# A change to a kernel

A Trainium2 kernel in raw Bass. Each change is traced through the code before it is run; then its result is given, and at the end why.

## The inputs

From the reference program:

~~~python
kernel_name = 'mk_flamingo_gated_d4_seqx_r8_e3a90e'
~~~

The reference program's inputs, by name, type and shape:

~~~text
x: float32 [8, 128, 256]
ctx_2048: float32 [8, 128, 256]
mask_BxS2_ik0: int32 [8, 128]
g_xattn: float32 [4]
g_ffn: float32 [4]
L0_xattn_Wq: float32 [128, 128]
L0_xattn_bq: float32 [128]
L0_xattn_Wk: float32 [128, 128]
L0_xattn_bk: float32 [128]
L0_xattn_Wv: float32 [128, 128]
L0_xattn_bv: float32 [128]
L0_xattn_Wo: float32 [128, 128]
L0_xattn_bo: float32 [128]
L0_ffn_w_gate: float32 [256, 8]
L0_ffn_w1: float32 [8, 256, 1024]
L0_ffn_w2: float32 [8, 1024, 256]
L1_xattn_gamma: float32 []
L1_ffn_gate_w: float32 [704, 256]
L1_ffn_up_w: float32 [704, 256]
L1_ffn_down_w: float32 [256, 704]
L1_ffn_gate_s: float32 [704]
L1_ffn_up_s: float32 [704]
L1_ffn_down_s: float32 [256]
L2_xattn_Wq: float32 [256, 256]
L2_xattn_bq: float32 [256]
L2_xattn_Wk: float32 [256, 256]
L2_xattn_bk: float32 [256]
L2_xattn_Wv: float32 [256, 256]
L2_xattn_bv: float32 [256]
L2_xattn_Wo: float32 [256, 256]
L2_xattn_bo: float32 [256]
L2_xattn_ln_gamma: float32 [256]
L2_xattn_ln_beta: float32 [256]
L2_xattn_residual_scale: float32 []
L2_ffn_centroids: float32 [16, 256]
L2_ffn_gate_bias: float32 [16]
L2_ffn_wg_s: float32 [256, 256]
L2_ffn_wu_s: float32 [256, 256]
L2_ffn_wd_s: float32 [256, 256]
L2_ffn_wg: float32 [16, 256, 128]
L2_ffn_wu: float32 [16, 256, 128]
L2_ffn_wd: float32 [16, 128, 256]
L3_xattn_Wq: float32 [256, 256]
L3_xattn_bq: float32 [256]
L3_xattn_Wkv: float32 [256, 512]
L3_xattn_bkv: float32 [512]
L3_xattn_Wp: float32 [256, 256]
L3_xattn_bp: float32 [256]
L3_ffn_Wr: float32 [256, 4]
L3_ffn_br: float32 [4]
L3_ffn_Wg: float32 [4, 256, 1024]
L3_ffn_Wu: float32 [4, 256, 1024]
L3_ffn_Wd: float32 [4, 1024, 256]
~~~

## The kernel

This version passes the check below. Parts that the changes do not touch are left out, as marked.

~~~python
from contextlib import ExitStack
import concourse.bass as bass
from concourse import mybir
F32 = mybir.dt.float32
BF16 = mybir.dt.bfloat16
FP16 = mybir.dt.float16
I32 = mybir.dt.int32
U32 = mybir.dt.uint32
ALU = mybir.AluOpType
ACT = mybir.ActivationFunctionType
AX = mybir.AxisListType
class Layer:
    def __init__(self, layer=None, H=None, d=None, U=None, nb=None, TC=None, T=None, NC=None,
                 has_max=None, G=None, halves=None, parts=None, rows=None, lows=None):
        self.layer, self.H, self.d, self.U, self.nb, self.TC, self.T, self.NC = layer, H, d, U, nb, TC, T, NC
        self.has_max, self.G, self.halves = has_max, G, halves
        self.parts, self.rows, self.lows = parts, rows, lows
class Blk:
    def __init__(self, widths=None, item=None, off=None, F=None):
        self.widths, self.item, self.off, self.F = widths, item, off, F
# ... lines 21 to 23 left out
class Record:
    def __init__(self, kind=None, kind_of=None, A=None, u=None, b=None, i=None, g=None, c=None,
                 j=None, tc=None, h=None, k=None, m=None, n=None, o=None, p=None, s=None, q=None,
                 sg=None, clip=None, un=None, item=None, free=None, stats=None, last_P=None,
# ... lines 28 to 32 left out
        self.kind, self.kind_of, self.A, self.u, self.b, self.i, self.g, self.c = kind, kind_of, A, u, b, i, g, c
        self.j, self.tc, self.h, self.k, self.m, self.n, self.o, self.p = j, tc, h, k, m, n, o, p
        self.s, self.q, self.sg, self.clip, self.un, self.item, self.free, self.stats = s, q, sg, clip, un, item, free, stats
        self.last_P, self.last_S, self.neg, self.layer, self.xn, self.lm, self.first, self.blk = last_P, last_S, neg, layer, xn, lm, first, blk
        self.tg, self.ch, self.width, self.h_free, self.last_T, self.last_m, self.done_before, self.m_prev = tg, ch, width, h_free, last_T, last_m, done_before, m_prev
        self.m_prev2, self.m_last_norm, self.prev_m, self.clip3, self.exp_i, self.after, self.x_after, self.m_x = m_prev2, m_last_norm, prev_m, clip3, exp_i, after, x_after, m_x
        self.m_v, self.m_t, self.o_of, self.packed, self.packed_before = m_v, m_t, o_of, packed, packed_before
        self.b0 = b0
P = 128
NB = 8
D = 256
# ... lines 44 to 53 left out
SLOTW = 6144
BANKS = 3
TILES2 = 2 * NB + 15
# ... lines 57 to 62 left out
CONST = [("ident", 128), ("before", 128), ("ones", 128), ("desc", 16), ("base", 8), ("trash", 8),
         ("mhalf", 1), ("sumsel", 32), ("tiles", 32), ("zero", 1)]
def offsets(items):
    at, out = 0, {}
    for name, n in items:
        out[name] = (at, at + n)
        at += n
    return out, at
# ... lines 71 to 77 stand in the diff
    if layer == 1:
        return [Blk(widths=[128] * 5 + [64], item=8, off=0, F=704)]
    return [Blk(widths=[128] * 2, item=9, off=0, F=256)]
def merge(*streams):
    order = []
    for k, (thunks, start, end) in enumerate(streams):
        for i, thunk in enumerate(thunks):
# ... lines 85 to 87 left out
TIMES = [
    dict(front=0.339, store=0.638, packs=0.799, max=1.019, max_end=1.768, neg=1.872, body=2.312, end=3.927, start=0.37, span=1.018, max_first=1.418),
    dict(front=0.315, store=0.667, packs=1.343, max=1.871, max_end=2.607, neg=2.791, body=3.334, end=5.361, start=0.069, span=0.983, max_first=1.89),
    dict(front=0.498, store=0.58, packs=0.683, body=1.604, end=3.227, start=0.084, span=1.053),
    dict(front=0.077, fronts=[0.0, 0.01, 0.02, 0.03, 0.04, 0.058, 0.06, 0.079], store=0.294, packs=0.3, max=1.011, max_end=1.919, neg=2.006, body=1.639, end=3.415, start=0, span=1.008, max_first=1.026)]
def plan():
# ... lines 94 to 96 left out
    last = dict(onorm=None, norm={}, neg={}, out_y=None, quant_t=None)
# ... lines 98 to 103 left out
    def add(kind, **k):
        s = Record(kind=kind, **k)
        steps.append(s)
        return s
    def stats(b, after=None):
# ... lines 109 to 114 left out
    def wload(i):
        add("wload", item=i, free=item_free.get(i - 2))
    def eload(e, part):
        add("eload", i=e, j=part, free=item_free.get((e - 4, part)))
    def quant(r, scaled):
        s = add("quant", un=r, s=scaled, prev_m=last["quant_t"])
# ... lines 121 to 123 left out
        A = ATT[3]
# ... lines 125 to 154 left out
        def turn(c):
            return lambda: last_turn.append(add("vturn", c=c, m=take("M")).m)
        return [turn(c) for c in range(NB)] + [lambda: add("vstore", m=last_turn[-1])]
    def attention(A, later, before):
# ... lines 159 to 219 left out
        def maxes(r):
# ... lines 221 to 223 left out
            for part in range(A.parts):
                tiles = []
# ... lines 226 to 234 left out
                def turn(part=part):
                    last["neg"][r.neg[part]] = add("negmax", A=A, un=r, j=part, i=r.neg[part], m=take("M")).m
                out.append((tiles, split, turn))
            return out
        def body(r):
            tiles = [(g, c) for g in range(A.G) for c in range(A.NC)]
# ... lines 241 to 269 left out
            for i in range(len(tiles) + lag + 1):
                def f(i=i):
                    if i < len(tiles):
                        st(i)
                    if A.layer == 3 and 0 <= i - 1 < len(tiles):
                        rnd(i - 1)
                    k = i - lag
                    if 0 <= k - 1 < len(tiles) and tiles[k - 1][1] == A.NC - 1:
                        onorm(k - 1)
                    if 0 <= k < len(tiles):
                        pv(k)
                        r.o_of[tiles[k][0]] = r.o
                out.append(f)
            return out
        def finish(r):
            def ot(m):
                def f():
                    s = add("ot", A=A, un=r, c=m, m=take("M"), m_last_norm=r.m_last_norm, m_prev=last["out_y"])
                    r.m_t = (r.m_t or []) + [s.m]
                return f
            def oy(j):
                def f():
                    s = add("oy", A=A, un=r, j=j, m=take("M"))
                    last["out_y"] = s.m
# ... lines 294 to 307 left out
        at = TIMES[A.layer]
        streams = [([thunk], time, time) for thunk, time in before]
        for u in range(A.U):
            first, store, packs = front(u)
            if "fronts" in at:
                streams += [([thunk], u + t, u + t) for thunk, t in zip(first, at["fronts"])]
            else:
                streams += [(first, u, u + at["front"])]
            streams += [(store, u + at["store"], u + at["store"]),
                        (packs, u + at["packs"], u + at["packs"] + 0.02)]
            if A.layer == 0:
                streams += [([lambda r=units[u]: add("bias", un=r)], u + at["body"], u + at["body"])]
            if A.layer == 0 and u == 0:
# ... lines 321 to 326 stand in the diff
                for tiles, split, turn in maxes(units[u]):
                    begin += step
                    streams += [(tiles, begin - step, begin), ([split], begin, begin),
                                ([turn], begin + at["neg"] - at["max_end"], begin + at["neg"] - at["max_end"])]
            body_end = u + at["body"] + at["span"]
            batches = range(units[u].b0, units[u].b0 + A.nb)
            streams += [(body(units[u]), u + at["body"], body_end), (finish(units[u]), body_end + at["start"], u + at["end"]),
                        ([f for b in batches for f in later(b)], u + at["end"] + 0.1, u + at["end"] + 0.9)]
        merge(*streams)
    def turned(layer):
        def thunks(b):
            def f():
                add("xt", layer=layer, xn=normed(b), m=take("M"))
            def g():
                last["lm"] = add("xl", layer=layer, b=b, m=take("M"), m_prev=steps_m(b)).m
# ... lines 342 to 345 left out
    def route(layer, m):
        add("route", layer=layer, m=m, lm=last["lm"], exp_i=take("exp"))
# ... lines 348 to 393 left out
    def sorted_experts():
# ... lines 395 to 399 left out
        tiles = []
        def sx(t):
            tiles.append(Record(i=t, sg=[], g=[]))
            tiles[t].m_x = add("sx", i=t, m=take("M")).m
# ... lines 404 to 408 left out
        def sh(t, j):
            r = tiles[t]
            r.m = (r.m or []) + [add("sh", i=t, j=j, g=r.g[j], m=take("M"), m_prev=tiles[t - 2].s if t >= 2 else None).m]
        def sd(t):
            r = tiles[t]
            r.s = add("sd", i=t, un=r, s=take("M")).s
        add("sx_load", i=None)
        sx(0)
        for t in range(TILES3):
# ... lines 418 to 420 left out
            if t + 1 < TILES3:
                sx(t + 1)
# ... lines 423 to 432 left out
    def sorted_pairs():
        barrier()
        add("wload", item=11, free=None)
        add("w3load", item="w_at3")
# ... lines 437 to 440 left out
        add("t_load")
        tiles = {}
        def tx(t):
            tiles[t] = Record(i=t)
            tiles[t].m_x = add("tx", i=t, m=take("M")).m
        def tu(t):
            add("tu", i=t, un=tiles[t], m_x=tiles[t].m_x, n=take("T"), sg=take("sg"))
        def th(t):
            tiles[t].m = add("th", i=t, m=take("M")).m
        def td(t):
            tiles[t].s = add("td", i=t, un=tiles[t], m=tiles[t].m, s=take("M")).s
        for t in range(-2, TILES2 + 1):
            for part, i in ((tx, t + 2), (tu, t + 1), (th, t), (td, t - 1)):
                if 0 <= i < TILES2:
# ... lines 455 to 461 stand in the diff
            def f():
                add("combine2", b=b, m=shared)
                stats(b)
            return f
        return [(combine(b), 0.01 * b - 0.02 if b < 2 else 0.06 * b) for b in range(NB)]
    def dense(layer):
# ... lines 468 to 471 left out
        def down(work):
# ... lines 473 to 480 left out
            s_last[0] = item_free[blk.item] = s.n
            if tg == 1:
                if layer == 1:
                    wload(9)
                    wload(10)
        xt_last = [s.m for s in steps if s.kind == "xt"][-1]
        for blk in blocks:
            for tg in range(2):
                h = hcount
                hcount += 1
                for ch, width in enumerate(blk.widths):
# ... lines 492 to 498 left out
    before = []
    for i, A in enumerate(ATT):
        attention(A, turned(A.layer), before)
        before = (moe_capacity, lambda: dense(1), sorted_pairs, sorted_experts)[i]()
    return steps
def flamingo(nc, t, out):
# ... lines 505 to 508 left out
    for s in steps:
        if s.kind == "negmax":
            neg_count[s.i % 2] += 16 * s.A.lows
# ... lines 512 to 515 left out
    with ExitStack() as ctx:
# ... lines 517 to 520 left out
        def sem(name):
            return ctx.enter_context(nc.semaphore(name))
# ... lines 523 to 530 left out
        whole = sb("whole", [P, SLOTW + 17408 + NB * D])
        w0 = whole[:, 0:SLOTW]
        arena = whole[:, SLOTW:SLOTW + 17408]
        ctx_s = whole[:, SLOTW + 17408:].rearrange("p (b n) -> p b n", b=NB)
        QP = arena[:, 0:6144].bitcast(BF16).rearrange("p (r n) -> p r n", r=3)
        KP = arena[:, 6144:14336].bitcast(BF16)
        VA = arena[:, 14336:17408].rearrange("p (r w e) -> p r w e", r=3, e=EW)
        VQ = arena[:, 14336:16384].bitcast(FP16).rearrange("p (w e) -> p w e", e=EW)
        VQ_made = arena[:, 0:2048].bitcast(FP16).rearrange("p (w e) -> p w e", e=EW)
        VU = arena[:, 16384:16640].bitcast(FP16).rearrange("p (h e) -> p h e", e=EW)
        VU_made = arena[:, 2048:2304].bitcast(FP16)
        VU_sum = arena[:, 2304:2816]
        minus = arena[:, 16640:16768].bitcast(FP16)
        Hb = arena[:, 0:8192].rearrange("p (r c n) -> p r c n", r=2, c=8)
# ... lines 545 to 551 stand in the diff
                     [SLOTW + 14336, SLOTW + 15360, SLOTW + 16384, SLOTW + 7168]]
        def expert(e, word, n):
            at = EXPERT_AT[e % 4][word // 1024] + word % 1024
            return whole[:, at:at + n]
        Pt = sb("Pt", [P, 3, 1024])
# ... lines 557 to 575 left out
        rows = sb("rows", [P, row_n])
# ... lines 577 to 601 left out
        lg = sb("lg", [P, NB, 16])
        r8 = sb("r8", [P, 6, NB])
        idx = sb("idx", [P, 2, NB], I32)
# ... lines 605 to 607 left out
        ra, rb, rc, oh, cm = [Pt[:, 2, 128 * i:128 * (i + 1)].rearrange("p (b e) -> p b e", b=NB)
# ... lines 609 to 613 left out
        sx = xn[:, 0:4, :]
# ... lines 615 to 621 left out
        more = whole[:, SLOTW + 17408:]
        xd = nc.dram_tensor("scr_sorted", [TILES2 * P, D], F32).ap()
        sod = nc.dram_tensor("scr_sorted_out", [TILES2 * P, D], F32).ap()
# ... lines 625 to 630 left out
        def row(name):
            return rows[:, row_at[name][0]:row_at[name][1]]
        def col(name, j=0, n=P):
            return cols[0:n, col_at[name][0] + j:col_at[name][0] + j + 1]
        def const(name):
            return cst[:, cst_at[name][0]:cst_at[name][1]]
        first_in = sem("first_in")
        const_in = sem("const_in")
# ... lines 639 to 644 stand in the diff
        earlier_in = sem("earlier_in")
        ctx_in = sem("ctx_in")
        w3_in = sem("w3_in")
        var_ready = sem("var_ready")
        rstd_ready = sem("rstd_ready")
        xn_ready = sem("xn_ready")
        bank_ready, bank_used = ring("bank_ready"), ring("bank_used")
# ... lines 652 to 684 left out
        eo_out = pair("eo_out")
        gathered = [sem(f"gathered{b}") for b in range(NB)]
        combined = sem("combined")
        sorted_in = [sem(f"sorted_in{i}") for i in range(4)]
        sorted_out = [sem(f"sorted_out{i}") for i in range(4)]
# ... lines 690 to 695 stand in the diff
        experts_in = sem("experts_in")
        hidden3 = sem("hidden3")
        combined3 = sem("combined3")
        out_done = sem("out_done")
# ... lines 700 to 703 left out
        def uses2(i):
            return (TILES2 - 1 - i) // 4 + 1
        def turn(eng, ready, n):
            eng.wait_ge(ready[n % len(ready)], n // len(ready) + 1)
        def free(eng, used, n):
# ... lines 709 to 720 left out
        def scratch(tiles, A, g):
            if A.halves == 2:
                return tiles[g % 2]
            return tiles[g % 2].rearrange("c p n -> (c p) n")[0:3 * P, :].rearrange("(c p) n -> c p n", p=P)
# ... lines 725 to 735 left out
        def _(sp):
# ... lines 737 to 742 left out
            sp.dma_start(rows[:, :], t["rows"].partition_broadcast(P)).then_inc(const_in, 16)
# ... lines 744 to 747 left out
            for s in steps:
                if s.kind == "barrier":
                    sp.wait_ge(rstd_ready, s.stats)
                elif s.kind == "attn_begin":
                    A = s.A
                    if A.has_max:
                        for r in range(4 if A.layer == 3 else 3):
                            sp.dma_start(KP[A.rows:A.rows + A.lows, 4096 * r:4096 * (r + 1)], t["ones3"][0:A.lows, :]
# ... lines 756 to 761 left out
                elif s.kind == "w3load":
                    sp.dma_start(w_at2[:, :, :, :], t[s.item]).then_inc(w3_in, 16)
                    if s.item == "w_at2":
                        sp.dma_start(earlier, t["earlier"]).then_inc(earlier_in, 16)
                        sp.dma_start(powers, t["powers"]).then_inc(earlier_in, 16)
                elif s.kind == "wload":
                    i, slot = s.item, s.item % 2
                    if s.free is not None:
                        turn(sp, bank_ready, s.free)
                    if i == 11:
# ... lines 772 to 781 stand in the diff
                        sp.wait_ge(v3_stored, 32)
# ... lines 783 to 792 stand in the diff
                elif s.kind == "loads":
                    i = s.i
                    if i < 8:
                        e, q = i // 4, i % 4
                        sp.dma_start(expert(e, q * 1024, 1024), t[f"w{e}"][:, q * 1024:(q + 1) * 1024]
# ... lines 798 to 802 left out
                    else:
                        r0, r1 = (i - 10) * NT, min((i - 9) * NT, TILES2 * P)
                        sp.dma_start(xd[r0:r1, :], t["zeros"][0:r1 - r0, :]).then_inc(zero_in, 16)
                elif s.kind == "eload":
                    if s.free is not None:
                        turn(sp, bank_ready if s.j else T_ready, s.free)
# ... lines 809 to 811 left out
                elif s.kind == "store":
                    A, u = s.A, s.un
                    w = A.halves * A.T // 2
                    def store(dst, src, sem):
                        for m in range(2):
                            rows_ = slice(m * P, (m + 1) * P) if A.halves == 2 else slice(0, P)
                            at = 0 if A.halves == 2 else m * w
                            sp.dma_start(dst[:, rows_, at:at + w].rearrange("c p n -> p c n"),
# ... lines 820 to 854 left out
                elif s.kind == "ext":
# ... lines 856 to 858 left out
                    for k in [0, 1] if e == 0 else ([e + 1] if e + 1 < 8 else []):
                        if k >= 2:
                            turn(sp, bank_ready, ext_m[k - 2])
                        sp.dma_start(xe[:, k % 2, 0:256], xd[k * P:(k + 1) * P, :]).then_inc(xe_in[k % 2], 16)
                elif s.kind == "w3first":
                    sp.wait_ge(w_in[0], 16 * 3)
                    sp.sem_inc(experts_in, 16)
                    sp.wait_ge(PV_done, s.p + 1)
                    sp.dma_start(whole[:, SLOTW:2 * SLOTW], t["w13"]).then_inc(experts_in, 16)
                elif s.kind == "sx_load":
                    sp.wait_ge(experts_in, 32)
                    sp.dma_start(whole[:, 2 * SLOTW:3 * SLOTW], t["w14"]).then_inc(experts_in, 16)
                    sp.wait_ge(experts_in, 48)
                    sp.dma_start(whole[:, 3 * SLOTW:4 * SLOTW], t["w15"]).then_inc(experts_in, 16)
# ... lines 873 to 881 left out
        def _(pe):
# ... lines 883 to 897 left out
            def weights(item):
                if item not in w_seen:
                    w_seen.add(item)
                    pe.wait_ge(w_in[item % 2], 16 * ((item - 8) // 2 + 1))
# ... lines 902 to 907 left out
            for s in steps:
# ... lines 909 to 983 left out
                    tok = (s.un.b0 + s.j) * P
                    project(dst, lambda kd: xn_t[:, kd, tok:tok + P], lambda kd: w_at2[:, 0, kd, :], 2
                            ).then_inc(bank_ready[s.m % BANKS], 1)
                elif s.kind == "smax":
# ... lines 988 to 993 stand in the diff
                    if A.layer == 3:
                        h, half = s.j // 2, s.j % 2
                        ins = pe.matmul(dst, lhsT=q_at[:, h * A.T + s.tc * P:h * A.T + (s.tc + 1) * P],
                                        rhs=k_at[:, h * NT + half * 512:h * NT + (half + 1) * 512],
# ... lines 998 to 1005 left out
                elif s.kind == "negmax":
# ... lines 1007 to 1009 left out
                    w = A.lows * A.H // A.parts
# ... lines 1011 to 1014 left out
                elif s.kind == "st":
                    A, u = s.A, s.un
                    K = A.rows + A.lows
                    if s.neg is not None:
                        pe.wait_ge(neg_in[s.neg % 2], neg_after[s.neg])
                    if s.first:
                        if A.has_max:
# ... lines 1022 to 1024 left out
                    free(pe, T_used, s.n)
# ... lines 1026 to 1033 left out
                elif s.kind == "pv":
# ... lines 1035 to 1055 left out
                    for i in range(4):
# ... lines 1057 to 1059 left out
                        first, last = s.c == 0, s.c == A.NC - 1
# ... lines 1061 to 1082 left out
                elif s.kind == "ot":
# ... lines 1084 to 1086 left out
                    HD = A.H * A.d
                    for j in range(2):
                        at = j * P if A.layer == 2 else j * HD + s.c * P
                        ins = pe.transpose(dst[:, j * P:(j + 1) * P], On[:, u.g % 2, at:at + P], ident)
# ... lines 1091 to 1110 left out
                elif s.kind == "route" and s.layer == 0:
                    dst = m_begin(s.m)
                    pe.wait_ge(route_pe, 1)
                    pe.matmul(dst[:, 0:64], lhsT=const("before"), rhs=oh[:, :, 0:8], start=True, stop=False)
                    pe.matmul(dst[:, 0:64], lhsT=const("ones"), rhs=rc[:, :, 0:8], start=False, stop=True
                              ).then_inc(bank_ready[s.m % BANKS], 1)
                elif s.kind == "route" and s.layer == 2:
                    dst = m_begin(s.m)
                    pe.wait_ge(route_pe, 2)
                    pe.matmul(dst[:, 0:128], lhsT=const("before"), rhs=cm[:, :, :], start=True, stop=False)
                    pe.matmul(dst[:, 0:128], lhsT=const("ones"), rhs=rc[:, :, :], start=False, stop=True)
                    pe.matmul(dst[:, 128:144], lhsT=const("ones"), rhs=ra[:, 0, :], start=True, stop=True
                              ).then_inc(bank_ready[s.m % BANKS], 1)
                elif s.kind == "tx":
                    dst = m_begin(s.m)
                    pe.wait_ge(sorted_in[s.i % 4], 16 * (s.i // 4 + 1))
                    for kd in range(2):
                        ins = pe.transpose(dst[:, kd * P:(kd + 1) * P], sx[:, s.i % 4, kd * P:(kd + 1) * P], ident)
                    ins.then_inc(bank_ready[s.m % BANKS], 1)
                elif s.kind == "tu":
# ... lines 1131 to 1136 stand in the diff
                    for kd in range(2):
                        ins = pe.matmul(psT[:, s.n % 2, 0:256], lhsT=xeT[:, s.i % 2, kd, :],
                                        rhs=whole[:, bass.ds(s.un.k * 768 + kd * 256, 256)], start=(kd == 0), stop=(kd == 1))
                    ins.then_inc(T_ready[s.n % 2], 1)
                elif s.kind == "th":
# ... lines 1142 to 1144 left out
                elif s.kind == "td":
                    dst = m_begin(s.s)
                    evacuated(pe, s.m)
                    pe.matmul(dst, lhsT=hT2[:, s.i % 2, :], rhs=whole[:, bass.ds(s.un.k * 768 + 512, 256)],
                              start=True, stop=True).then_inc(bank_ready[s.s % BANKS], 1)
                elif s.kind == "route" and s.layer == 3:
                    dst = m_begin(s.m)
                    pe.wait_ge(route_pe, 3)
                    pe.matmul(dst[:, 0:32], lhsT=const("before"), rhs=oh[:, :, 0:4], start=True, stop=False)
# ... lines 1154 to 1156 left out
                elif s.kind == "sx":
                    dst = m_begin(s.m)
                    pe.wait_ge(sorted_in[s.i % 4], 16 * (uses2(s.i % 4) + s.i // 4 + 1))
                    for kd in range(2):
                        ins = pe.transpose(dst[:, kd * P:(kd + 1) * P], sx[:, s.i % 4, kd * P:(kd + 1) * P], ident)
                    ins.then_inc(bank_ready[s.m % BANKS], 1)
                elif s.kind == "su":
# ... lines 1164 to 1169 left out
                    free(pe, T_used, s.n)
                    for k in range(2):
                        for kd in range(2):
                            at = k * 2048 + kd * 1024 + s.j * 512
                            ins = pe.matmul(psT[:, s.n % 2, k * 512:(k + 1) * 512], lhsT=xeT[:, s.i % 2, kd, :],
                                            rhs=whole[:, bass.ds(s.un.k * SLOTW + at, 512)], start=(kd == 0), stop=(kd == 1))
                    ins.then_inc(T_ready[s.n % 2], 1)
                elif s.kind == "sh":
                    free(pe, bank_used, s.m)
# ... lines 1179 to 1182 left out
                elif s.kind == "sd":
                    free(pe, bank_used, s.s)
# ... lines 1185 to 1198 left out
                elif s.kind == "exu":
                    e = s.i
                    pe.wait_ge(expert_in[0][e % 4], 32 * (e // 4 + 1))
                    free(pe, T_used, s.n)
# ... lines 1203 to 1208 left out
                elif s.kind == "exd":
                    e = s.i
                    pe.wait_ge(expert_in[1][e % 4], 32 * (e // 4 + 1))
                    free(pe, bank_used, s.s)
# ... lines 1213 to 1217 left out
                elif s.kind == "gu":
                    W, F, ch, w = whole[:, W_AT[s.blk.item]:], s.blk.F, s.ch, s.width
                    weights(s.blk.item)
                    if s.ch == 0:
                        evacuated(pe, s.m)
                    free(pe, T_used, s.n)
                    for k in range(2):
                        at = s.blk.off + k * 2 * F + ch * P
                        ins = project(psT[0:w, s.n % 2, k * 512:(k + 1) * 512],
                                      lambda kd: W[:, at + kd * F:at + kd * F + w],
                                      lambda kd: xn_t[:, kd, s.tg * 512:(s.tg + 1) * 512], 2)
                    ins.then_inc(T_ready[s.n % 2], 1)
                elif s.kind == "down":
                    W, off = whole[:, W_AT[s.blk.item]:], s.blk.off + 4 * s.blk.F
                    free(pe, bank_used, s.n)
# ... lines 1233 to 1236 left out
                    last = len(s.blk.widths) - 1
                    for ch, w in enumerate(s.blk.widths):
                        ins = pe.matmul(psB[:, s.n % BANKS, 0:256], lhsT=hidden(s.layer)[0:w, s.h % 2, ch, s.tc * P:(s.tc + 1) * P],
                                        rhs=W[0:w, off + ch * 256:off + (ch + 1) * 256], start=(ch == 0), stop=(ch == last))
                    ins.then_inc(bank_ready[s.n % BANKS], 1)
# ... lines 1242 to 1247 stand in the diff
                    act.wait_ge(rstd_ready, s.stats)
                elif s.kind == "prepare":
                    act.wait_ge(const_in, 16 * 6)
                    act.activation(tg[:, 0:8], rows[:, 0:8], ACT.Tanh).then_inc(gates_done, 1)
# ... lines 1252 to 1266 left out
                elif s.kind in ("fq", "fk"):
# ... lines 1268 to 1272 left out
                    scale = float(A.d) ** -0.5 if is_q else 1.0
# ... lines 1274 to 1298 left out
                elif s.kind == "negmax":
# ... lines 1300 to 1303 left out
                    w = A.lows * A.H // A.parts
# ... lines 1305 to 1333 left out
                elif s.kind == "route":
                    act.wait_ge(route_a, s.exp_i + 1)
                    n = {0: 8, 2: 16, 3: 4}[s.layer]
                    act.activation(ra[:, :, 0:n], ra[:, :, 0:n], ACT.Exp, scale=-1.0 if s.layer == 2 else 1.0
                                   ).then_inc(route_b, 1)
                elif s.kind == "ext":
                    e = s.i
# ... lines 1341 to 1356 stand in the diff
                        act.dma_start(sx[:, i, :], xd[i * P:(i + 1) * P, :]).then_inc(sorted_in[i], 16)
                elif s.kind == "sx":
                    turn(act, bank_ready, s.m)
                    act.activation(xeT[:, s.i % 2, :, :], m_slot(s.m).rearrange("p (k n) -> p k n", k=2), ACT.Copy
                                   ).then_inc(bank_used[s.m % BANKS], 1)
                    if s.i + 4 < TILES3:
                        act.dma_start(sx[:, s.i % 4, :], xd[(s.i + 4) * P:(s.i + 5) * P, :]).then_inc(sorted_in[s.i % 4], 16)
# ... lines 1364 to 1386 left out
        def _(dve):
            chained = [0]
            def link(ins):
                chained[0] += 1
                ins.then_inc(dve_chain, 1)
                dve.wait_ge(dve_chain, chained[0])
# ... lines 1393 to 1396 left out
            def bc(ap, shape):
                return ap.to_broadcast(shape)
            def quantise(src, dst, H, n):
                s4 = src.rearrange("p (j d h) -> p j h d", j=n, h=H)
                scale = qs[:, 0, 0:n * H].rearrange("p (j h) -> p j h", j=n)
                link(dve.tensor_reduce(scale, s4, AX.X, ALU.max, apply_absolute_value=True))
# ... lines 1403 to 1433 left out
            for s in steps:
# ... lines 1435 to 1451 left out
                elif s.kind == "prepare":
# ... lines 1453 to 1462 left out
                    dve.sem_inc(bias_made, 1)
                elif s.kind == "bias_out":
# ... lines 1465 to 1468 left out
                    dve.sem_inc(bias_made, 1)
# ... lines 1470 to 1517 left out
                elif s.kind == "smax":
                    A = s.A
                    turn(dve, bank_ready, s.n)
                    if A.layer == 3:
                        at = s.tc * 32 + s.j
                        dve.tensor_reduce(mxp[:, s.un.g % 2, at:at + 1], psB[:, s.n % BANKS, :], AX.X, ALU.max
                                          ).then_inc(bank_used[s.n % BANKS], 1)
                    else:
                        at = s.tc * A.H + 2 * s.j
# ... lines 1527 to 1553 left out
                elif s.kind == "st" and s.A.layer == 2:
# ... lines 1555 to 1560 left out
                    dve.sem_inc(clipped, 1)
                elif s.kind == "onorm":
# ... lines 1563 to 1568 left out
                    HD = A.H * A.d
# ... lines 1570 to 1579 left out
                elif s.kind == "oy":
                    A, u = s.A, s.un.u
                    turn(dve, bank_ready, s.m)
                    if A.layer == 0:
# ... lines 1584 to 1586 left out
                        dve.sem_inc(bank_used[s.m % BANKS], 1)
# ... lines 1588 to 1608 left out
                elif s.kind == "xl":
                    n = {0: 8, 2: 16, 3: 4}[s.layer]
                    turn(dve, bank_ready, s.m)
                    dve.tensor_copy(lg[:, s.b, 0:n], m_slot(s.m)[:, 0:n]).then_inc(bank_used[s.m % BANKS], 1)
                elif s.kind == "route":
# ... lines 1614 to 1618 left out
                    if s.layer in (0, 3):
                        first_max(L, n, oh[:, :, 0:n])
                        mx = r8[:, 0, :].unsqueeze(2).to_broadcast([P, NB, n])
                        dve.tensor_tensor(ra[:, :, 0:n], L, mx, ALU.subtract).then_inc(route_a, 1)
# ... lines 1623 to 1626 left out
                    if s.layer == 3:
# ... lines 1628 to 1631 left out
                        dve.sem_inc(route_pe, 1)
# ... lines 1633 to 1643 left out
                        link(dve.tensor_scalar(ra[:, 1, :], const("tiles")[:, 0:16], ra[:, 0, 1:2], None, ALU.is_ge))
                        for e in range(2, 4):
                            link(dve.scalar_tensor_tensor(out=ra[:, 1, :], in0=const("tiles")[:, 0:16], scalar=ra[:, 0, e:e + 1],
                                                          in1=ra[:, 1, :], op0=ALU.is_ge, op1=ALU.add))
# ... lines 1648 to 1653 left out
                        dve.tensor_copy(idx[:, 0, :], r8[:, 5, :]).then_inc(routed3, 1)
                    elif s.layer == 0:
# ... lines 1656 to 1658 left out
                        dve.sem_inc(route_pe, 1)
                        turn(dve, bank_ready, s.m)
                        dve.tensor_tensor(rb[:, :, 0:8], m_slot(s.m)[:, 0:64].rearrange("p (b e) -> p b e", b=NB),
                                          oh[:, :, 0:8], ALU.mult).then_inc(bank_used[s.m % BANKS], 1)
                        turn(dve, bank_used, s.m)
                        link(dve.tensor_reduce(r8[:, 4, :], rb[:, :, 0:8], AX.X, ALU.add))
                        link(dve.tensor_tensor(rb[:, :, 0:8], oh[:, :, 0:8],
                                               const("base").unsqueeze(1).to_broadcast([P, NB, 8]), ALU.mult))
                        link(dve.tensor_reduce(r8[:, 5, :], rb[:, :, 0:8], AX.X, ALU.add))
                        link(dve.tensor_tensor(r8[:, 5, :], r8[:, 5, :], r8[:, 4, :], ALU.add))
                        link(dve.tensor_scalar(r8[:, 4, :], r8[:, 4, :], float(P), None, ALU.is_lt))
                        link(dve.tensor_tensor(r8[:, 5, :], r8[:, 5, :], r8[:, 4, :], ALU.mult))
                        link(dve.tensor_copy(idx[:, 1, :], r8[:, 5, :]))
                        link(dve.tensor_scalar(r8[:, 1, :], r8[:, 4, :], -1.0, 1.0, ALU.mult, ALU.add))
                        link(dve.tensor_tensor(r8[:, 1, :], r8[:, 1, :], const("trash"), ALU.mult))
                        link(dve.tensor_tensor(r8[:, 5, :], r8[:, 5, :], r8[:, 1, :], ALU.add))
                        link(dve.tensor_tensor(r8[:, 3, :], r8[:, 3, :], r8[:, 4, :], ALU.mult))
                        dve.tensor_copy(idx[:, 0, :], r8[:, 5, :]).then_inc(routed, 1)
                    else:
                        link(dve.tensor_scalar(ra[:, :, :], L, -87.0, None, ALU.max))
                        dve.sem_inc(route_a, 1)
                        dve.wait_ge(route_b, s.exp_i + 1)
                        link(dve.tensor_scalar(rc[:, :, :], ra[:, :, :], 1.0, None, ALU.add))
                        link(dve.reciprocal(ra[:, :, :], rc[:, :, :]))
                        gb = row("gb2").unsqueeze(1).to_broadcast([P, NB, 16])
                        link(dve.tensor_tensor(rc[:, :, :], ra[:, :, :], gb, ALU.add))
                        first_max(rc[:, :, :], 16, oh[:, :, :])
                        link(dve.tensor_scalar(lg[:, :, :], oh[:, :, :], -1e30, None, ALU.mult))
                        link(dve.tensor_tensor(rc[:, :, :], rc[:, :, :], lg[:, :, :], ALU.add))
                        first_max(rc[:, :, :], 16, lg[:, :, :])
                        for k, pick in enumerate((oh, lg)):
                            link(dve.tensor_tensor(cm[:, :, :], pick[:, :, :], ra[:, :, :], ALU.mult))
                            link(dve.tensor_reduce(wts[:, k, :], cm[:, :, :], AX.X, ALU.add))
                        link(dve.tensor_tensor(r8[:, 2, :], wts[:, 0, :], wts[:, 1, :], ALU.add))
                        link(dve.tensor_scalar(r8[:, 2, :], r8[:, 2, :], 1e-9, None, ALU.add))
                        link(dve.reciprocal(r8[:, 3, :], r8[:, 2, :]))
                        link(dve.tensor_scalar(r8[:, 3, :], r8[:, 3, :], tg[:, 6:7], None, ALU.mult))
                        link(dve.tensor_tensor(wts[:, :, :], wts[:, :, :], r8[:, 3, :].unsqueeze(1).to_broadcast([P, 2, NB]),
                                               ALU.mult))
                        link(dve.tensor_tensor(cm[:, :, :], oh[:, :, :], lg[:, :, :], ALU.add))
                        link(dve.memset(rc[:, 0, :], 0.0))
                        for b in range(1, NB):
                            link(dve.tensor_tensor(rc[:, b, :], rc[:, b - 1, :], cm[:, b - 1, :], ALU.add))
                        link(dve.tensor_tensor(ra[:, 0, :], rc[:, NB - 1, :], cm[:, NB - 1, :], ALU.add))
                        dve.sem_inc(route_pe, 1)
                        turn(dve, bank_ready, s.m)
                        link(dve.tensor_copy(rb[:, :, :], m_slot(s.m)[:, 0:128].rearrange("p (b e) -> p b e", b=NB)))
                        dve.tensor_scalar(ra[:, 1, :], m_slot(s.m)[:, 128:144], 1.0 / P, 0.5 - 0.5 / P, ALU.mult, ALU.add
                                          ).then_inc(bank_used[s.m % BANKS], 1)
                        turn(dve, bank_used, s.m)
                        link(dve.tensor_scalar(ra[:, 1, :], ra[:, 1, :], MAGIC, MAGIC, ALU.add, ALU.subtract))
                        dve.wait_ge(earlier_in, 32)
                        grid = tmp[:, 0:256].rearrange("p (e f) -> p e f", e=16)
# ... lines 1712 to 1731 stand in the diff
                    if e >= 2:
                        dve.wait_ge(eo_out[e % 2], 16 * (e // 2))
                    dve.tensor_copy(eo[:, e % 2, :], psB[:, s.s % BANKS, 0:256]).then_inc(bank_used[s.s % BANKS], 1)
                elif s.kind == "tu":
                    turn(dve, T_ready, s.n)
# ... lines 1737 to 1740 left out
                    dve.sem_inc(hidden2, 1)
                elif s.kind == "td":
# ... lines 1743 to 1753 left out
                elif s.kind == "su":
# ... lines 1755 to 1761 left out
                    dve.sem_inc(hidden3, 1)
# ... lines 1763 to 1766 left out
                elif s.kind == "combine3":
                    b = s.b
                    dve.wait_ge(gathered3[b], 16)
                    dve.scalar_tensor_tensor(out=x[:, b, :], in0=gathered_x[:, b, :], scalar=r8[:, 3, b:b + 1],
                                             in1=x[:, b, :], op0=ALU.mult, op1=ALU.add).then_inc(combined3, 1)
                elif s.kind == "combine":
                    b = s.b
                    dve.wait_ge(gathered[b], 16)
                    dve.scalar_tensor_tensor(out=x[:, b, :], in0=gathered_x[:, b, :], scalar=r8[:, 3, b:b + 1],
# ... lines 1776 to 1805 left out
        def _(pool):
            chained = [0]
            def link(ins):
                chained[0] += 1
                ins.then_inc(pool_chain, 1)
                pool.wait_ge(pool_chain, chained[0])
# ... lines 1812 to 1821 left out
            for s in steps:
# ... lines 1823 to 1887 left out
                elif s.kind == "scatter2":
                    if s.b == 0:
                        pool.wait_ge(routed2, 1)
                    for k in range(2):
                        pool.indirect_dma_start(xd, bass.IndirectOffsetOnAxis(ap=idx[:, k, s.b:s.b + 1].bitcast(U32), axis=0),
                                                xn[:, s.b, :], None).then_inc(scattered2, 16)
# ... lines 1894 to 1920 left out
def pack(sp, A, dst, src, width, sem, is_q, heads=None):
    at, (h0, h1) = 0, heads or (0, A.H)
    for first in range(3):
        n = 3 - first
        c0 = first if is_q else 0
        rows = dst[at * A.d:(at + n) * A.d, 0:A.H * width].rearrange("r (h n) -> r h n", h=A.H)
# ... lines 1927 to 1967 left out
        np.eye(P, dtype=np.float32), np.triu(np.ones((P, P), np.float32), 1), np.ones((P, P), np.float32),
# ... lines 1969 to 2006 left out
~~~

## The check

Each version is built for the chip and then run in the instruction-level simulator with its race detector on. The run must end, and the outputs must be finite and agree with the reference within bounds. A version can fail by a data race, a semaphore race, a deadlock, NaN or inf, wrong values, a read of memory that it has not written, or a refusal by the build. The simulator fills memory that was never written with NaN and refuses most reads of bytes that still belong to an earlier tile. The race detector takes semaphore waits and drains, with what follows from them, as order. Queue order serves between TensorE's matmuls and transposes, except in the row-tile case below; on another engine it does not order a compute instruction's write after an earlier compute instruction's read, whatever the distance. It also counts as data races, when nothing orders them, two engines on one PSUM bank and 32-partition quadrant, reads included; two matmuls from different row tiles of one tiling mode into one bank and quadrant; and two Pool instructions in which different Q7 cores both read or both write the same 16 partitions, the cores being counted from each operand's start partition. A wait on an engine's compute instruction covers its earlier compute instructions. Most reads of SBUF or PSUM bytes last written under another tensor's name are refused, padding included.

## Change 1, to the kernel above

~~~diff
--- before.py
+++ after.py
@@ -71,7 +71,7 @@
 def attn(layer, heads, d, units, batches, tcs, chunks, has_max):
     return Layer(layer=layer, H=heads, d=d, U=units, nb=batches, TC=tcs, T=tcs * P,
                            NC=chunks, has_max=has_max, G=heads // 4, halves=heads * d // P, parts=2 if layer == 3 else 1,
-                           rows=6 * d, lows=(3 if layer == 3 else 2) if has_max else 0)
+                           rows=96, lows=(3 if layer == 3 else 2) if has_max else 0)
 ATT = [attn(0, 16, 8, 8, 1, 2, 2, True), attn(1, 8, 16, 8, 1, 2, 2, True),
        attn(2, 16, 16, 8, 1, 1, 1, False), attn(3, 16, 16, 4, 2, 2, 8, True)]
 def ffn_blocks(layer):
@@ -321,6 +321,8 @@
                 streams += [([lambda: add("prepare", m=take("M"))], at["front"], at["front"]),
                             ([lambda: add("bias_out", m=take("M"))], at["max_first"], at["max_first"]),
                             ([lambda i=i: add("loads", i=i) for i in range(LOADS)], 2.0, 9.5)]
+            if A.layer == 3 and u == 1:
+                streams += [([lambda: add("w12load", s=last["td"])], u + at["body"] + 0.5, u + at["body"] + 0.5)]
             if A.has_max:
                 begin = u + at["max"] if u else at["max_first"]
                 step = (u + at["max_end"] - begin) / A.parts
@@ -455,7 +457,7 @@
                     part(i)
             if t in K3_AT:
                 add("k3load", i=K3_AT.index(t), m=shared)
-        add("wload", item=12, free=tiles[TILES2 - 1].s)
+        last["td"] = tiles[TILES2 - 1].s
         for b in range(NB):
             add("gather2", b=b)
         def combine(b):
@@ -545,7 +547,7 @@
         vf = arena[:, 0:2048].rearrange("p (m n) -> p m n", m=2)
         vr = arena[:, 2048:4096].rearrange("p (m n) -> p m n", m=2)
         vi = arena[:, 4096:5120].bitcast(BF16).rearrange("p (m n) -> p m n", m=2)
-        W_AT = {8: 0, 9: SLOTW + 12288, 10: 0, 11: SLOTW, 12: 0}
+        W_AT = {8: 0, 9: SLOTW + 12288, 10: 0, 11: SLOTW}
         Hb2 = arena[:, 6144:8192].rearrange("p (r c n) -> p r c n", r=2, c=2)
         EXPERT_AT = [[0, 1024, 2048, 3072], [4096, 5120, SLOTW + 12288, SLOTW + 13312],
                      [SLOTW + 8192, SLOTW + 9216, SLOTW + 10240, SLOTW + 11264],
@@ -639,6 +641,7 @@
         rest_in = sem("rest_in")
         cols_done = sem("cols_done")
         v_set = sem("v_set")
+        zeroed = sem("zeroed")
         bias_made, x_biased = sem("bias_made"), sem("x_biased")
         expert_in = [[sem(f"expert_in{j}_{i}") for i in range(4)] for j in range(2)]
         w_in = pair("w_in")
@@ -690,6 +693,7 @@
         scattered2, scattered3 = sem("scattered2"), sem("scattered3")
         gathered2 = [sem(f"gathered2_{b}") for b in range(NB)]
         routed2, hidden2 = sem("routed2"), sem("hidden2")
+        table_made = sem("table_made")
         combined2 = sem("combined2")
         gathered3 = [sem(f"gathered3_{b}") for b in range(NB)]
         routed3 = sem("routed3")
@@ -772,10 +776,6 @@
                         sp.wait_ge(w_in[1], 16)
                     w = t[f"w{i}"]
                     sp.dma_start(whole[:, W_AT[i]:W_AT[i] + w.shape[1]], w).then_inc(w_in[slot], 16)
-                elif s.kind == "t_load":
-                    sp.wait_ge(scattered2, 16 * 2 * NB)
-                    for i in range(4):
-                        sp.dma_start(sx[:, i, :], xd[i * P:(i + 1) * P, :]).then_inc(sorted_in[i], 16)
                 elif s.kind == "k3load":
                     if s.i == 0:
                         turn(sp, bank_ready, s.m)
@@ -783,10 +783,6 @@
                         sp.dma_start(VQ[:, :, :], dv3).then_inc(v3_in, 16)
                         sp.dma_start(VU[:, :, :], du3.rearrange("p (h e) -> p h e", e=EW)).then_inc(v3_in, 16)
                     pack(sp, ATT[3], KP[:, :], dk3, NT, k3_in, is_q=False, heads=(4 * s.i, 4 * s.i + 4))
-                elif s.kind == "tx":
-                    if s.i + 4 < TILES2:
-                        turn(sp, bank_ready, s.m)
-                        sp.dma_start(sx[:, s.i % 4, :], xd[(s.i + 4) * P:(s.i + 5) * P, :]).then_inc(sorted_in[s.i % 4], 16)
                 elif s.kind == "td":
                     turn(sp, bank_used, s.s)
                     sp.dma_start(sod[s.i * P:(s.i + 1) * P, :], so[:, s.i % 4, :]).then_inc(sorted_out[s.i % 4], 16)
@@ -988,6 +984,8 @@
                     A, u, K = s.A, s.un, s.A.rows
                     if s.first:
                         wait_packs(pe, s)
+                        if A.layer == 0 and u.u < 3:
+                            pe.wait_ge(zeroed, 32 * (u.u + 1))
                     free(pe, bank_used, s.n)
                     dst = psB[:, s.n % BANKS, :]
                     q_at, k_at = QP[0:K, u.g % 3, :], kslot(A, u)[0:K, :]
@@ -1131,6 +1129,7 @@
                     if s.i == 0:
                         weights(10)
                         weights(11)
+                        pe.wait_ge(table_made, 1)
                     s.un.k = tile_expert(s.i, 15)
                     evacuated(pe, s.m_x)
                     free(pe, T_used, s.n)
@@ -1242,6 +1241,10 @@
         @block.scalar
         def _(act):
             act.wait_ge(first_in, 16 * 5)
+            for i in range(3):
+                for at in (2048 * i, 6144 + 2048 * i):
+                    act.dma_start(arena[48:96, at:at + 2048], t["zeros"][0:384, :].rearrange("(p k) n -> p (k n)", k=8)
+                                  ).then_inc(zeroed, 16)
             act.wait_ge(cols_done, 1)
             for s in steps:
                 if s.kind == "barrier":
@@ -1341,16 +1344,25 @@
                     turn(act, bank_ready, s.m)
                     act.activation(xeT[:, e % 2, :, :], m_slot(s.m).rearrange("p (k n) -> p k n", k=2), ACT.Copy
                                    ).then_inc(bank_used[s.m % BANKS], 1)
+                elif s.kind == "t_load":
+                    act.wait_ge(scattered2, 16 * 2 * NB)
+                    for i in range(4):
+                        act.dma_start(sx[:, i, :], xd[i * P:(i + 1) * P, :]).then_inc(sorted_in[i], 16)
                 elif s.kind == "tx":
                     turn(act, bank_ready, s.m)
                     act.activation(xeT[:, s.i % 2, :, :], m_slot(s.m).rearrange("p (k n) -> p k n", k=2), ACT.Copy
                                    ).then_inc(bank_used[s.m % BANKS], 1)
+                    if s.i + 4 < TILES2:
+                        act.dma_start(sx[:, s.i % 4, :], xd[(s.i + 4) * P:(s.i + 5) * P, :]).then_inc(sorted_in[s.i % 4], 16)
                 elif s.kind == "tu":
                     turn(act, T_ready, s.n)
                     act.activation(sg[:, s.sg % 2, 0:P], psT[:, s.n % 2, 0:P], ACT.Silu).then_inc(silu_done, 1)
                 elif s.kind == "th":
                     turn(act, bank_ready, s.m)
                     act.activation(hT2[:, s.i % 2, :], m_slot(s.m)[:, 0:P], ACT.Copy).then_inc(bank_used[s.m % BANKS], 1)
+                elif s.kind == "w12load":
+                    turn(act, bank_ready, s.s)
+                    act.dma_start(whole[:, 0:SLOTW], t["w12"]).then_inc(w_in[0], 16)
                 elif s.kind == "sx_load":
                     act.wait_ge(scattered3, 16 * NB)
                     for i in range(4):
@@ -1712,20 +1724,21 @@
                         link(dve.tensor_tensor(grid, earlier.rearrange("p (e f) -> p e f", e=16),
                                                ra[:, 1, :].unsqueeze(1).to_broadcast([P, 16, 16]), ALU.mult))
                         link(dve.tensor_reduce(ra[:, 2, :], grid, AX.X, ALU.add))
+                        link(dve.tensor_scalar(ra[:, 3, :], ra[:, 2, :], float(P), None, ALU.mult))
+                        link(dve.tensor_tensor(rb[:, :, :], rb[:, :, :], ra[:, 3, :].unsqueeze(1).to_broadcast([P, NB, 16]),
+                                               ALU.add))
+                        for k, pick in enumerate((oh, lg)):
+                            link(dve.tensor_tensor(cm[:, :, :], pick[:, :, :], rb[:, :, :], ALU.mult))
+                            link(dve.tensor_reduce(r8[:, 5, :], cm[:, :, :], AX.X, ALU.add))
+                            link(dve.tensor_copy(idx[:, k, :], r8[:, 5, :]))
+                        dve.sem_inc(routed2, 1)
                         grid = tmp[:, :].rearrange("p (t e) -> p t e", t=32)
                         link(dve.tensor_tensor(grid, const("tiles").unsqueeze(2).to_broadcast([P, 32, 16]),
                                                ra[:, 2, :].unsqueeze(1).to_broadcast([P, 32, 16]), ALU.is_ge))
                         link(dve.tensor_reduce(tmp2[:, 0:32], grid, AX.X, ALU.add))
                         link(dve.tensor_scalar(tmp2[:, 0:32], tmp2[:, 0:32], 1.0, None, ALU.subtract))
                         pack_tiles(tmp2[:, 0:32], 32)
-                        link(dve.tensor_scalar(ra[:, 2, :], ra[:, 2, :], float(P), None, ALU.mult))
-                        link(dve.tensor_tensor(rb[:, :, :], rb[:, :, :], ra[:, 2, :].unsqueeze(1).to_broadcast([P, NB, 16]),
-                                               ALU.add))
-                        for k, pick in enumerate((oh, lg)):
-                            link(dve.tensor_tensor(cm[:, :, :], pick[:, :, :], rb[:, :, :], ALU.mult))
-                            link(dve.tensor_reduce(r8[:, 5, :], cm[:, :, :], AX.X, ALU.add))
-                            link(dve.tensor_copy(idx[:, k, :], r8[:, 5, :]))
-                        dve.sem_inc(routed2, 1)
+                        dve.sem_inc(table_made, 1)
                 elif s.kind == "exd":
                     e = s.i
                     turn(dve, bank_ready, s.s)
~~~

### Trace

1. The hunks in order:
 - `rows=96` replaces `6 * d`. Only layer 0 (d=8) changes with has_max: 48 becomes 96.
 - A `w12load` step is added in attention layer 3, u=1.
 - `wload(12)` is dropped for `last["td"]`, and W_AT loses 12.
 - Semaphores `zeroed` and `table_made` are new.
 - `t_load` and the refill in `tx` leave SP.
 - smax on PE waits on `zeroed`.
 - tu on PE waits on `table_made`.
 - ACT issues six zero DMAs into arena partitions 48 to 95.
 - ACT takes `t_load`, the `tx` refill and `w12load`.
 - The layer 2 route on DVE makes idx before the tile table, using ra row 3.

2. Row count. For layers 1 and 3, 6*16 = 96, so nothing moves. For layer 0, the ones go by `KP[A.rows:A.rows + A.lows, ...]` to partitions 96 and 97, and st takes K = 96 + 2 = 98. smax takes K = 96. Does anything fill partitions 48 to 95? `pack` writes from `at * A.d`, three pieces plus two plus one of 8 rows, so 48 rows, 0 to 47. The gap must come from the zero DMAs.

3. Zero coverage. QP is arena words 0 to 6143 in 3 slots of 4096 bf16, that is 2048 words each: 0, 2048, 4096. KP starts at word 6144, and its slots 0 to 2 start at 6144, 8192 and 10240. The loop `for at in (2048 * i, 6144 + 2048 * i)` gives (0, 6144), (2048, 8192), (4096, 10240). That covers all six slots. Zero words are bf16 zeros. The source is 384 rows; `(p k) n` with k=8 gives 48 partitions of 8*n. The xd fill uses the same `zeros` against D = 256 columns, so n = 256 and 2048 words match. The destination of 48 partitions is legal for DMA.

4. Zero DMA order against other writers. Packs write 0 to 47 and the ones write 96 up, both disjoint. PE reads after its smax wait, and u=0, 1, 2 between them wait for 32, 64, 96. Later units reuse slots whose rows 48 to 95 stay zero. `kslot` is left out, but three slots for layers below 3 match the ones loop.

5. What does `zeroed` count? The six DMAs are issued back to back on ACT:
 - i=0: words 0 and 6144, meant as counts 16 and 32.
 - i=1: 2048 and 8192, meant as 48 and 64.
 - i=2: 4096 and 10240, meant as 80 and 96.
There is no wait on `zeroed` between them on ACT. All six raise one semaphore and can be in flight together. At u=0 PE runs `pe.wait_ge(zeroed, 32 * (u.u + 1))`, that is 32.

6. Can 32 be met without i=0 having landed? The Trainium skill, DMA: Bandwidth & Descriptors, states that completion is not FIFO per issuing engine, and that two DMAs in flight on one semaphore let a later one's increments fill the count of an earlier one. The outer dim 48 gives k=16, so each DMA adds sixteen separate increments. Value 32 can be made from partial increments of all six, or from the two of i=1. The same holds at u=1 for 64. Only u=2 at 96 needs every increment.

7. Is there another line that orders the first two? `wait_packs` waits for pack DMAs on SP, into other partitions. Those packs depend on projected and stored data, but the printed lines show no wait on `zeroed` anywhere except in smax. ACT's `cols_done` wait after the issue is unrelated. Even if an earlier ACT instruction is covered by a later wait on ACT, that covers the issue of a DMA, not its landing. So the wait of 32 stands alone. Elsewhere this kernel keeps counts exact: `experts_in` waits 32 before issuing the next load, and sorted_in, gathered and others have one semaphore per slot. The new semaphore has neither.

8. Time does not settle it: the DMAs start early and the first smax comes later, so the real values would probably be zero by then. The check is over order, and a wait that different increments can meet is a fault by itself.

9. `w12load`. `last["td"]` is set in sorted_pairs, which runs before attention(ATT[3]), so the lambda finds it. ACT waits `turn(act, bank_ready, s.s)` for the last td, whose PE order covers all readers of item 10 in words 0 to 6143. w_in[0] counts items 8, 10, 12: 16, 32, 48. The PE wait for item 10 is 32, and the new load comes only after the td that follows that wait. `w3first` waits for 16*3 = 48, which this load supplies. No cycle appears, since td needs nothing from layer 3.

10. Moved loads. Removed with `t_load` on SP is `wait_ge(scattered2, 256)`; ACT repeats it before overwriting sx, which aliases xn, the scatter's source. In `tx` ACT's refill follows `turn(act, bank_ready, s.m)`, so the transpose that read the slot is done. For s.i=0 tile 4 goes to slot 0, count 32 awaited at i=4; for the last refill i=26 tile 30 goes to slot 2, as TILES2 = 31. Each slot's next DMA follows the PE wait on its previous one, so sorted_in stays exact. SP's remaining td store waits on bank_used itself.

11. Route. `ra[:, 3, :]` holds tile start times 128, written and linked before rb reads it. ra row 2 stays unscaled for the later `is_ge` grid, as before. r8[:, 5] is rewritten per k after its copy is linked. idx is complete before `routed2`, and tmp is reused only after the linked reduce. `table_made` follows pack_tiles, and PE waits for 1 before the first `tile_expert`. Whether pack_tiles links its last instruction is left out. All operands are SBUF fp32 of matching shape.

12. Weighing. Layout, coverage, weights and route hold in the printed lines. The one fault, met first at layer 0, u=0, is the partial wait on `zeroed` at 32 while six unordered DMAs raise it to 96. It exists on every schedule as a semaphore race. The unordered zero data under it would also be a data race on the QP and KP rows, but the ambiguous wait is its cause and is met at the wait. The forecast is a report on semaphore `zeroed`.

Verdict before the run: it fails with a semaphore race (chance of passing: 9 in 100).

### Result

The version failed with a semaphore race.

~~~text
SemaphoreRace: PE (I-866) waits for semaphore $105 zeroed >= 32, which can be met by Activation (I-9972) (incremented it to 16), Activation (I-9973) (incremented it to 32) and also by Activation (I-9976) (incremented it to 80), Activation (I-9977) (incremented it to 96): on hardware the wait may pass after either.
~~~

## Trying a fix

Step 6 found this: I-9972 and I-9973 are the counted increments of `zeroed` to 16 and 32; I-9976 and I-9977, to 80 and 96, are ordered after neither. The repair must count every increment; one wait for all 96 needs no new semaphore.

~~~diff
--- before.py
+++ after.py
@@ -985,6 +985,6 @@
                     if s.first:
                         wait_packs(pe, s)
-                        if A.layer == 0 and u.u < 3:
-                            pe.wait_ge(zeroed, 32 * (u.u + 1))
+                        if A.layer == 0 and u.u == 0:
+                            pe.wait_ge(zeroed, 96)
                     free(pe, bank_used, s.n)
                     dst = psB[:, s.n % BANKS, :]
~~~

Six DMAs of 16 make 96, so no increment is left uncounted. The first `smax` of unit 0 precedes the other units' score matmuls on PE, so one wait covers all six regions. It cannot deadlock, since ACT issues the DMAs before its step loop. What remains is a fault hidden so far: left-out code that still assumes 48 rows in layer 0, or the end of `pack_tiles` before `table_made`. Both seem less likely than a pass. Chance of passing: 82 in 100.

The patched version passed the check.

The run confirms the cure: no wait on `zeroed` now counts part of the 96. It was not run on a chip. Unit 0 waits for the zeros of units 1 and 2 too, which is more order than its own slots need; their overlap with unit 0's first scores is given up. The forecast's unit order on PE fits `TIMES`, but it rests on left-out lines: part of `merge`, and the lines that add the `smax` steps. The forecast's "must count every increment" is too strict: waits on ACT for 32 and for 64 before it issues the second and third pair of DMAs would order the later increments after the counted ones, though that was not tried. No other printed place needs mending.

## Why change 1 failed

The deciding rule is that, on a semaphore raised by DMAs alone, an increment which a wait did not count is safe only when it is ordered after the wait or after the increments that were counted. The Trainium skill, DMA: Bandwidth & Descriptors, denies the second order to DMAs in flight together. Before the change, `rows` was 48 in layer 0, so `smax` did not read the gap rows and nothing had to zero them. On a chip they might not be zero yet when `smax` reads them with K = 96; wrong values are possible, but no such run is shown.

The trace in hindsight. The verdict was right, and steps 5 and 6 decided it. One sentence of step 11 is false, though the verdict does not rest on it: "All operands are SBUF fp32" does not hold for `idx`, which is allocated as `I32` and is the output of `dve.tensor_copy(idx[:, k, :], r8[:, 5, :])`. Step 8's "would probably be zero by then" is a guess about timing. Steps 4 and 11 leave `kslot` and `pack_tiles` open as left out; the patched version passes in the simulator with both as they are. The data race that step 12 names under the wait is not shown by a message of its own, and the patched version does not have it.

To carry over. When a wait counts only part of a semaphore's increments, check that each increment it leaves out is ordered after the wait or after the increments it counts. For DMAs in flight together on one semaphore, a wait on it tells that their data has landed only at their full total.
